# A change to a kernel

A Trainium2 kernel in raw Bass. Each change is traced through the code before it is run; then its result is given, and at the end why.

## The inputs

From the reference program:

~~~python
kernel_name = 'mk_cond_resid_d2_seqx_r8_1b612b'
_drawn_inputs = setup_inputs
def setup_inputs(seed: int=0):
    np.random.seed(seed)
    _w = jnp.asarray
    def _rec_inputs():
        import jax
        import jax.numpy as jnp
        _rk = jax.random.key(seed)
        x = -0.000125 + 0.9999 * jax.random.normal(jax.random.fold_in(_rk, 1), (64, 32, 512), jnp.float32)
        _lenS = 32 - jax.random.randint(jax.random.fold_in(_rk, 7), (64,), 0, max(1, 32 // 4) + 1, jnp.int32)
        _lenS2 = 32 - jax.random.randint(jax.random.fold_in(_rk, 8), (64,), 0, max(1, 32 // 4) + 1, jnp.int32)
        condB_codebook = -0.0625 + 0.715345 * jax.random.normal(jax.random.fold_in(_rk, 11), (64,), jnp.float32)
        itok_B_0_15 = jax.random.randint(jax.random.fold_in(_rk, 12), (64,), 0, 16, jnp.int32)
        return (x, condB_codebook, itok_B_0_15)
    x, condB_codebook, itok_B_0_15 = _rec_inputs()
    def _L0_cond_setup():
        import jax, jax.numpy as jnp
        import numpy as np
        GROUP = 128
        LORA_ALPHA = 32.0
        LORA_RANK = 64
        key = jax.random.key(seed)
        k1, k2, k3, k4 = jax.random.split(key, 4)
        O, I = (512, 512)
        x = jax.random.normal(k1, (4, 256, I), dtype=jnp.float32)
        weight = jax.random.normal(k2, (O, I), dtype=jnp.float32) * 0.02
        wg = weight.reshape(O, I // GROUP, GROUP)
        scale_log = jnp.log(jnp.clip(jnp.max(jnp.abs(wg), axis=2, keepdims=True), 1e-05))
        codebook = jnp.array([-1.0, -0.25, 0.0, 1.0], dtype=jnp.float32)
        lora_A = jax.random.normal(k3, (LORA_RANK, I), dtype=jnp.float32) * 0.02
        lora_B = jax.random.normal(k4, (O, LORA_RANK), dtype=jnp.float32) * 0.02
        return {'x': x, 'weight': weight, 'scale_log': scale_log, 'codebook': codebook, 'lora_A': lora_A, 'lora_B': lora_B}
    _L0_cond_all = _L0_cond_setup()
    _L0_cond_in = {k: v for k, v in _L0_cond_all.items() if k in ('weight', 'scale_log', 'lora_A', 'lora_B')}
    del _L0_cond_all
    def _L1_cond_setup():
        import jax, jax.numpy as jnp
        import numpy as np
        B, C, T = (64, 32, 512)
        S, D = (16, 32)
        key = jax.random.key(seed)
        k1, k2, k3 = jax.random.split(key, 3)
        x = jax.random.normal(k1, (B, C, T), dtype=jnp.float32)
        condition = jax.random.randint(k2, (B,), 0, S, dtype=jnp.int64)
        bound = float(np.sqrt(6.0 / C))
        weights = jax.random.uniform(k3, (S, C, D), dtype=jnp.float32, minval=-bound, maxval=bound)
        return {'x': x, 'condition': condition, 'weights': weights}
    _L1_cond_all = _L1_cond_setup()
    _L1_cond_in = {k: v for k, v in _L1_cond_all.items() if k in ('weights',)}
    del _L1_cond_all
    return {'x': x, 'condB_codebook': condB_codebook, 'itok_B_0_15': itok_B_0_15, 'L0_cond_weight': _L0_cond_in['weight'], 'L0_cond_scale_log': _L0_cond_in['scale_log'], 'L0_cond_lora_A': _L0_cond_in['lora_A'], 'L0_cond_lora_B': _L0_cond_in['lora_B'], 'L1_cond_weights': _L1_cond_in['weights']}
def setup_inputs(seed=0):
    import zlib
    import numpy as np
    out = dict(_drawn_inputs(seed))
    spreads = {}
    factors = {}
    for name, (base, spread) in spreads.items():
        noise = np.random.default_rng([zlib.crc32(name.encode()), seed]).standard_normal(out[name].shape)
        drawn = base * np.exp(spread * noise) if base else spread * noise
        out[name] = jnp.asarray(drawn.astype(out[name].dtype))
    for name, factor in factors.items():
        out[name] = (out[name] * factor).astype(out[name].dtype)
    return out
~~~

## The kernel

This version passes the check below.

~~~python
from contextlib import ExitStack
import concourse.bass as bass
from concourse import mybir
ALU = mybir.AluOpType
ACT = mybir.ActivationFunctionType
F32 = mybir.dt.float32
F32R = mybir.dt.float32r
I32 = mybir.dt.int32
AX_X = mybir.AxisListType.X
P = 128
BIG = 1.5e38
SLOTS = 8
LORA_SCALE = 32.0 / 64.0
LOG2E = 1.4426950408889634
LN2_HI = 0.693359375
LN2_LO = -2.12194440e-4
ROUND = 1.5 * 2.0 ** 23 + 127.0
EXP_COEFFS = [1 / 5040.0, 1 / 720.0, 1 / 120.0, 1 / 24.0, 1 / 6.0, 0.5, 1.0]
def build(nc, x, codebook, tokens, weight, scale_log, lora_a, lora_b, experts, out):
    B, C, T = x.shape
    O, I = weight.shape
    R = lora_a.shape[0]
    L = codebook.shape[0]
    G = scale_log.shape[1]
    NE = experts.shape[0]
    PB = P // C
    RT = B * C // P
    OC = O // P
    IC = I // P
    HALVES = 2
    HO = O // HALVES
    UH = OC // HALVES
    NB_OUT = 3
    STORES = ((4, 4, 4, 4), (4, 4, 4, 2, 1, 1))
    LT = 2
    SHARED_SLOT = SLOTS - 1
    POOL_ADD_AT = (9,11,13)
    POOL_SLOTS = (4, 3)
    PE_UNITS = 1
    KEEP_WARM = (8,0)
    WARM_UP = 10
    Z_FIRST = (15,0,1)
    EARLY = sum(Z_FIRST)
    LATE_HIGH = 11
    TURN_AT = (12,13)
    assert G == IC and T == I and L == 64
    x_rows = x.rearrange("b c t -> (b c) t").rearrange("(r p) t -> p r t", p=P)
    out_rows = out.rearrange("b c t -> (b c) t").rearrange("(r p) t -> p r t", p=P)
    picked_dram = nc.dram_tensor("picked_dram", (B, C * C), F32, kind="Internal").ap()
    with ExitStack() as ctx:
        def sb(name, shape, dt=F32):
            return ctx.enter_context(nc.sbuf_tensor(name, shape, dt))
        def bank(name, shape):
            return ctx.enter_context(nc.psum_tensor(name, shape, F32))
        def sem(name):
            return ctx.enter_context(nc.semaphore(name))
        x_sb = sb("x_sb", [P, RT, T])
        w_sb = sb("w_sb", [P, OC, I])
        la_sb = sb("la_sb", [R, I])
        lb_sb = sb("lb_sb", [P, OC, R])
        slog = sb("slog", [P, OC, G])
        cb_raw = sb("cb_raw", [P, L])
        tok_sb = sb("tok_sb", [B, 1], I32)
        picked = sb("picked", [B, C * C])
        blocks = sb("blocks", [P, RT, P])
        ident = sb("ident", [P, P])
        cb = sb("cb", [P, L])
        half_cb = sb("half_cb", [P, L])
        cbmax = sb("cbmax", [P, 2])
        tree = sb("tree", [P, L + 1])
        used = sb("used", [P, L])
        unused = sb("unused", [P, L])
        level = sb("level", [P, L])
        held = sb("held", [P, L + 1])
        step = sb("step", [P, L])
        step_up = sb("step_up", [P, L])
        key = sb("key", [P, L])
        match = sb("match", [P, SLOTS, L])
        junk = sb("junk", [P, L])
        top = sb("top", [P, SLOTS])
        top_step = sb("top_step", [P, SLOTS])
        base = sb("base", [P, 1])
        count = sb("count", [P, 1])
        count_i = sb("count_i", [P, 1], I32)
        warm_sb = sb("warm_sb", [P, 1])
        NSC = OC * G
        e_x = sb("e_x", [P, NSC])
        e_t = sb("e_t", [P, NSC])
        e_k = sb("e_k", [P, NSC])
        e_r = sb("e_r", [P, NSC])
        e_2k = sb("e_2k", [P, NSC])
        e_p = sb("e_p", [P, 2, NSC])
        scale = sb("scale", [P, OC, G])
        rscale = sb("rscale", [P, OC, G])
        scale_diag = sb("scale_diag", [P, PE_UNITS, G, P])
        lora_sb = sb("lora_sb", [P, I])
        HI = UH * I
        lbt = sb("lbt", [R, O])
        norm = sb("norm", [P, HI])
        jump = sb("jump", [P, SLOTS, HI])
        acc = sb("acc", [P, HI])
        diff = acc
        quant = w_sb
        m_hi = sb("m_hi", [P, IC, O], F32R)
        m_lo = sb("m_lo", [P, IC, O], F32R)
        z_hi = sb("z_hi", [P, RT, IC, P], F32R)
        z_lo = sb("z_lo", [P, RT, IC, P], F32R)
        z_sb = x_sb
        out_sb = x_sb
        delta_ps = bank("delta_ps", [P, UH, I])
        turn_ps = bank("turn_ps", [P, IC, P])
        z_ps = [bank(f"z_ps{i}", [P, IC, P]) for i in range(2)]
        out_ps = bank("out_ps", [P, NB_OUT, 512])
        out_bank = [out_ps[:, k].rearrange("p (i n) -> p i n", i=IC) for k in range(NB_OUT)]
        turn_bank = [turn_ps[:], out_bank[2], turn_ps[:], z_ps[0][:]]
        early_z = [z_ps[0][:], z_ps[1][:], out_bank[0], out_bank[1]]
        def pool_adds(h, s):
            return h * POOL_SLOTS[0] + s - 1
        def z_bank_no(r):
            return r % (4 if r < EARLY else 2)
        lora_in = sem("lora_in")
        slog_in = sem("slog_in")
        cb_in = sem("cb_in")
        tok_in = sem("tok_in")
        w_in = [sem(f"w_in{u}") for u in range(OC)]
        XD = RT // LT
        x_in = [sem(f"x_in{i}") for i in range(XD)]
        picked_in = sem("picked_in")
        gather_started = sem("gather_started")
        blocks_clear = sem("blocks_clear")
        picked_ready = sem("picked_ready")
        pool_step = sem("pool_step")
        ident_ready = sem("ident_ready")
        blocks_ready = sem("blocks_ready")
        lbt_turned = sem("lbt_turned")
        lbt_ready = sem("lbt_ready")
        delta_ready = sem("delta_ready")
        delta_used = sem("delta_used")
        lora_saved = sem("lora_saved")
        picked_out = sem("picked_out")
        scale_ready = sem("scale_ready")
        scale_diag_ready = sem("scale_diag_ready")
        top_matched = sem("top_matched")
        top_step_picked = sem("top_step_picked")
        jump_ready = sem("jump_ready")
        pool_sum_ready = sem("pool_sum_ready")
        quant_ready = sem("quant_ready")
        warm = sem("warm")
        z_copied = sem("z_copied")
        turned = sem("turned")
        m_hi_ready = sem("m_hi_ready")
        m_lo_ready = sem("m_lo_ready")
        z_ready = sem("z_ready")
        z_hi_ready = sem("z_hi_ready")
        z_lo_ready = sem("z_lo_ready")
        out_ready = sem("out_ready")
        out_copied = sem("out_copied")
        stored = sem("stored")
        dve_step = sem("dve_step")
        search_step = sem("search_step")
        block = ctx.enter_context(nc.Block())
        @block.sync
        def _(sp):
            sp.dma_start(tok_sb[:], tokens.rearrange("(b o) -> b o", o=1)).then_inc(tok_in, 16)
            sp.dma_start(slog[:], scale_log.rearrange("(u p) g one -> p u (g one)", p=P)).then_inc(slog_in, 16)
            sp.dma_start(lb_sb[:], lora_b.rearrange("(u p) r -> p u r", p=P)).then_inc(lora_in, 16)
            sp.dma_start(la_sb[:], lora_a).then_inc(lora_in, 16)
            def load_w(u):
                sp.dma_start(w_sb[:, u], weight[u * P:(u + 1) * P]).then_inc(w_in[u], 16)
            def load_x(i):
                rows = slice(i * LT, (i + 1) * LT)
                sp.dma_start(x_sb[:, rows], x_rows[:, rows]).then_inc(x_in[i], 16)
            sp.wait_ge(gather_started, 1)
            load_w(0)
            load_w(1)
            sp.wait_ge(picked_ready, 1)
            sp.dma_start(picked_dram, picked[:]).then_inc(picked_out, 16)
            load_x(0)
            sp.wait_ge(picked_out, 16)
            sp.wait_ge(blocks_clear, 1)
            for q in range(PB):
                sp.dma_start(blocks[q * C:(q + 1) * C, :, q * C:(q + 1) * C],
                             picked_dram.rearrange("(r q) (c d) -> q c r d", q=PB, c=C)[q]
                             ).then_inc(blocks_ready, 16)
            for i in range(1, XD):
                load_x(i)
                if i == XD // 2:
                    load_w(2)
                    load_w(3)
            sent = 0
            for h in range(HALVES):
                r = 0
                for k in STORES[h]:
                    sent += 1
                    sp.wait_ge(out_copied, h * RT + r + k)
                    sp.dma_start(out_rows[:, r:r + k, h * HO:(h + 1) * HO],
                                 out_sb[:, r:r + k, h * HO:(h + 1) * HO]).then_inc(stored, 16)
                    r += k
            sp.wait_ge(stored, 16 * sent)
        @block.gpsimd
        def _(pool):
            nc.gpsimd.memset(ident[:], 0.0).then_inc(pool_step, 1)
            pool.wait_ge(pool_step, 1)
            nc.gpsimd.affine_select(out=ident[:], in_=ident[:], compare_op=ALU.not_equal, fill=1.0, base=0,
                                    pattern=[[-1, P]], channel_multiplier=1).then_inc(ident_ready, 1)
            pool.wait_ge(tok_in, 16)
            nc.gpsimd.indirect_dma_start(picked[:], None, experts.rearrange("e c d -> e (c d)"),
                                         bass.IndirectOffsetOnAxis(ap=tok_sb[:, 0:1], axis=0),
                                         engine_sem=gather_started).then_inc(picked_in, 16)
            nc.gpsimd.memset(blocks[:], 0.0).then_inc(blocks_clear, 1)
            pool.wait_ge(picked_in, 16)
            diagonal = picked[:, 0:C * C:C + 1]
            nc.gpsimd.tensor_scalar(diagonal, diagonal, 1.0, None, ALU.add).then_inc(picked_ready, 1)
            pool.wait_ge(top_matched, 1)
            nc.gpsimd.tensor_tensor(match[:], match[:],
                                    step_up[:].rearrange("p (o l) -> p o l", o=1).broadcast_to([P, SLOTS, L]),
                                    ALU.mult).then_inc(top_step_picked, 1)
            def add_step(h, s):
                pool.wait_ge(jump_ready, h * (POOL_SLOTS[0] + 1) + s + 1)
                if s > 1:
                    pool.wait_ge(pool_sum_ready, pool_adds(h, s))
                place, cols = (s, slice(0, HI)) if s < POOL_SLOTS[h] else (SHARED_SLOT, slice(I, HI))
                nc.gpsimd.tensor_tensor(jump[:, 0, cols], jump[:, 0, cols], jump[:, place, cols], ALU.add
                                        ).then_inc(pool_sum_ready, 1)
            for s in range(1, POOL_SLOTS[0] + 1):
                add_step(0, s)
            for r in range(RT):
                pool.wait_ge(z_copied, r + 1)
                if r >= LATE_HIGH:
                    pool.wait_ge(z_hi_ready, r + 1)
                flat = z_hi[:, r].rearrange("p i n -> p (i n)")
                nc.gpsimd.tensor_tensor(z_lo[:, r].rearrange("p i n -> p (i n)"), z_sb[:, r],
                                        flat.bitcast(F32), ALU.subtract).then_inc(z_lo_ready, 1)
                if r in POOL_ADD_AT:
                    add_step(1, POOL_ADD_AT.index(r) + 1)
        @block.scalar
        def _(act):
            act.dma_start(cb_raw[:], codebook.rearrange("(o l) -> o l", o=1).broadcast_to([P, L])
                          ).then_inc(cb_in, 16)
            act.wait_ge(ident_ready, 1)
            nc.scalar.activation(warm_sb[:], ident[:, 0:1], ACT.Copy).then_inc(warm, 1)
            act.wait_ge(lbt_turned, 1)
            nc.scalar.activation(lbt[:], turn_ps[0:R].rearrange("p a b -> p (a b)"), ACT.Copy,
                                 scale=LORA_SCALE).then_inc(lbt_ready, 1)
            act.wait_ge(scale_ready, 1)
            for u in range(PE_UNITS):
                for g in range(G):
                    nc.scalar.activation(scale_diag[:, u, g], ident[:], ACT.Copy,
                                         scale=scale[:, u, g:g + 1]).then_inc(scale_diag_ready, 1)
            act.wait_ge(delta_ready, UH)
            act.wait_ge(delta_used, 1)
            nc.scalar.activation(lora_sb[:], delta_ps[:, 1], ACT.Copy).then_inc(lora_saved, 1)
            def high_z(r):
                act.wait_ge(z_ready, r + 1)
                bank = early_z[z_bank_no(r)]
                if r < LATE_HIGH:
                    nc.scalar.activation(z_hi[:, r], bank, ACT.Copy).then_inc(z_hi_ready, 1)
                nc.scalar.activation(z_sb[:, r], bank.rearrange("p i n -> p (i n)"), ACT.Copy
                                     ).then_inc(z_copied, 1)
            def late_high(r):
                act.wait_ge(z_copied, r + 1)
                nc.scalar.activation(z_hi[:, r].rearrange("p i n -> p (i n)"), z_sb[:, r], ACT.Copy
                                     ).then_inc(z_hi_ready, 1)
            def high_m(u):
                act.wait_ge(turned, u + 1)
                nc.scalar.activation(m_hi[:, :, u * P:(u + 1) * P], turn_bank[u], ACT.Copy).then_inc(m_hi_ready, 1)
            def copy_out(n):
                h, r = n // RT, n % RT
                act.wait_ge(out_ready, n + 1)
                nc.scalar.activation(out_sb[:, r, h * HO:(h + 1) * HO], out_ps[:, n % NB_OUT, 0:HO],
                                     ACT.Copy).then_inc(out_copied, 1)
            for u in range(UH):
                for r in range(sum(Z_FIRST[:u]), sum(Z_FIRST[:u + 1])):
                    high_z(r)
                high_m(u)
            for r in range(sum(Z_FIRST[:UH]), EARLY):
                high_z(r)
            for r in range(RT):
                if r + EARLY < RT:
                    high_z(r + EARLY)
                copy_out(r)
                if r + LATE_HIGH < RT:
                    late_high(r + LATE_HIGH)
                if r == TURN_AT[0]:
                    high_m(2)
                if r == TURN_AT[1]:
                    high_m(3)
            for n in range(RT, 2 * RT):
                copy_out(n)
        @block.tensor
        def _(pe):
            pe.wait_ge(ident_ready, 1)
            for _ in range(WARM_UP):
                nc.tensor.matmul(delta_ps[:, 0, 0:P], ident[:], ident[:], start=True, stop=True)
            pe.wait_ge(lora_in, 32)
            for u in range(OC):
                last = nc.tensor.transpose(turn_ps[0:R, u, :], lb_sb[:, u, :], ident[:])
            last.then_inc(lbt_turned, 1)
            def delta(u):
                if u == 0:
                    pe.wait_ge(lbt_ready, 1)
                if u == UH:
                    pe.wait_ge(delta_used, 1)
                if u == UH + 1:
                    pe.wait_ge(lora_saved, 1)
                nc.tensor.matmul(delta_ps[:, u % UH], lbt[:, u * P:(u + 1) * P], la_sb[:], start=True,
                                 stop=True).then_inc(delta_ready, 1)
            def make_z(r):
                pe.wait_ge(x_in[r // (RT // XD)], 16)
                if r == 0:
                    pe.wait_ge(blocks_ready, 16 * PB)
                before = [t for t in range(r) if z_bank_no(t) == z_bank_no(r)]
                if before:
                    pe.wait_ge(z_copied, before[-1] + 1)
                for i in range(IC):
                    last = nc.tensor.matmul(early_z[z_bank_no(r)][:, i, :], x_sb[:, r, i * P:(i + 1) * P], blocks[:, r, :],
                                            start=True, stop=True)
                last.then_inc(z_ready, 1)
            def turn(u):
                pe.wait_ge(quant_ready, u + 1)
                if u == 0:
                    pe.wait_ge(scale_diag_ready, PE_UNITS * G)
                if u == 2:
                    pe.wait_ge(m_lo_ready, 1)
                if u == 3:
                    pe.wait_ge(z_copied, RT)
                own = slice(u * P, (u + 1) * P)
                for i in range(IC):
                    chunk = slice(i * P, (i + 1) * P)
                    if u >= PE_UNITS:
                        last = nc.tensor.transpose(turn_bank[u][:, i, :], quant[:, u, chunk], ident[:])
                        continue
                    nc.tensor.matmul(turn_bank[u][:, i, :], quant[:, u, chunk], scale_diag[:, u, i], start=True, stop=False)
                    if i == u:
                        nc.tensor.matmul(turn_bank[u][:, i, :], ident[:], ident[:], start=False, stop=False)
                    last = nc.tensor.matmul(turn_bank[u][:, i, :], la_sb[:, chunk], lbt[:, own], start=False, stop=True)
                last.then_inc(turned, 1)
            def product(n):
                h, r = n // RT, n % RT
                if r == 0:
                    pe.wait_ge(m_hi_ready, (h + 1) * UH)
                    pe.wait_ge(m_lo_ready, (h + 1) * UH)
                if h == 0:
                    pe.wait_ge(z_hi_ready, r + 1)
                    pe.wait_ge(z_lo_ready, r + 1)
                    before = [t for t in range(EARLY) if z_bank_no(t) == 2 + n]
                    if before:
                        pe.wait_ge(z_copied, before[-1] + 1)
                if n >= NB_OUT:
                    pe.wait_ge(out_copied, n - NB_OUT + 1)
                dst = out_ps[:, n % NB_OUT, 0:HO]
                cols = slice(h * HO, (h + 1) * HO)
                k = 0
                for i in range(IC):
                    for zz, mm in ((z_lo, m_hi), (z_hi, m_lo), (z_hi, m_hi)):
                        last = nc.tensor.matmul(dst, zz[:, r, i, :], mm[:, i, cols], start=(k == 0),
                                                stop=(k == 3 * IC - 1))
                        k += 1
                last.then_inc(out_ready, 1)
            delta(0)
            delta(1)
            for _ in range(KEEP_WARM[0]):
                nc.tensor.matmul(out_ps[:, 2, 0:P], ident[:], ident[:], start=True, stop=True)
            delta(2)
            delta(3)
            for _ in range(KEEP_WARM[1]):
                nc.tensor.matmul(out_ps[:, 2, 0:P], ident[:], ident[:], start=True, stop=True)
            make_z(0)
            for r in range(1, Z_FIRST[0]):
                make_z(r)
            turn(0)
            for r in range(Z_FIRST[0], sum(Z_FIRST[:2])):
                make_z(r)
            turn(1)
            for r in range(sum(Z_FIRST[:UH]), EARLY):
                make_z(r)
            for r in range(RT):
                if r + EARLY < RT:
                    make_z(r + EARLY)
                product(r)
                if r == TURN_AT[0]:
                    turn(2)
                if r == TURN_AT[1]:
                    turn(3)
            for n in range(RT, 2 * RT):
                product(n)
        @block.vector
        def _(dve):
            done = [0]
            def run(ins):
                done[0] += 1
                ins.then_inc(dve_step, 1)
                return done[0]
            def need(n):
                dve.wait_ge(dve_step, n)
            V = nc.vector
            dve.wait_ge(slog_in, 16)
            s_in = slog[:].rearrange("p u g -> p (u g)")
            a = run(V.tensor_scalar(e_x[:], s_in, -87.0, 88.0, ALU.max, ALU.min))
            dve.wait_ge(cb_in, 16)
            b = run(V.tensor_reduce(cbmax[:, 0:1], cb_raw[:], AX_X, ALU.max, apply_absolute_value=True))
            need(a)
            a = run(V.tensor_scalar(e_t[:], e_x[:], LOG2E, ROUND, ALU.mult, ALU.add))
            need(b)
            b = run(V.tensor_scalar(cbmax[:, 1:2], cbmax[:, 0:1], 1e-8, None, ALU.max))
            need(a)
            a = run(V.tensor_scalar(e_k[:], e_t[:], ROUND, None, ALU.subtract))
            need(b)
            b = run(V.reciprocal(cbmax[:, 0:1], cbmax[:, 1:2]))
            need(a)
            a = run(V.scalar_tensor_tensor(e_r[:], e_k[:], -LN2_HI, e_x[:], ALU.mult, ALU.add))
            need(b)
            b = run(V.tensor_scalar(cb[:], cb_raw[:], cbmax[:, 0:1], None, ALU.mult))
            need(a)
            a = run(V.scalar_tensor_tensor(e_r[:], e_k[:], -LN2_LO, e_r[:], ALU.mult, ALU.add))
            need(b)
            b = run(V.tensor_scalar(half_cb[:], cb[:], 0.5, None, ALU.mult))
            run(V.tensor_scalar(e_2k[:].bitcast(I32), e_t[:].bitcast(I32), 23, None, ALU.logical_shift_left))
            run(V.memset(tree[:, 0:1], -BIG))
            run(V.memset(tree[:, L:L + 1], BIG))
            run(V.memset(held[:, 0:1], 0.0))
            need(b)
            b = run(V.tensor_tensor(tree[:, 1:L], half_cb[:, 0:L - 1], half_cb[:, 1:L], ALU.add))
            need(a)
            a = run(V.tensor_scalar(e_p[:, 0], e_r[:], EXP_COEFFS[0], None, ALU.mult))
            n_exp = 1
            s = L // 4
            while s >= 1:
                nodes, low, high = tree[:, s:L:2 * s], tree[:, 0:L:2 * s], tree[:, 2 * s:L + 1:2 * s]
                need(b)
                b = run(V.tensor_tensor(nodes, nodes, low, ALU.max))
                need(a)
                a = run(V.scalar_tensor_tensor(e_p[:, n_exp % 2], e_p[:, (n_exp - 1) % 2], EXP_COEFFS[n_exp],
                                               e_r[:], ALU.add, ALU.mult))
                n_exp += 1
                need(b)
                b = run(V.tensor_tensor(nodes, nodes, high, ALU.min))
                s //= 2
            while n_exp < len(EXP_COEFFS):
                need(a)
                a = run(V.scalar_tensor_tensor(e_p[:, n_exp % 2], e_p[:, (n_exp - 1) % 2], EXP_COEFFS[n_exp],
                                               e_r[:], ALU.add, ALU.mult))
                n_exp += 1
            need(b)
            b = run(V.tensor_tensor(used[:], tree[:, 0:L], tree[:, 1:L + 1], ALU.is_lt))
            need(a)
            scale_flat = scale[:].rearrange("p u g -> p (u g)")
            a = run(V.scalar_tensor_tensor(scale_flat, e_p[:, (n_exp - 1) % 2], 1.0, e_2k[:], ALU.add, ALU.mult))
            need(b)
            b = run(V.tensor_scalar(unused[:], used[:], -1.0, 1.0, ALU.mult, ALU.add))
            b2 = run(V.tensor_tensor(level[:], used[:], cb[:], ALU.mult))
            k1 = run(V.tensor_scalar(key[:], used[:], 2 * BIG, -BIG, ALU.mult, ALU.add))
            need(a)
            a = run(V.reciprocal(rscale[:].rearrange("p u g -> p (u g)"), scale_flat))
            dve.sem_inc(scale_ready, 1)
            need(b2)
            b = run(V.tensor_tensor_scan(held[:, 1:L + 1], unused[:], level[:], 0.0, ALU.mult, ALU.add))
            need(k1)
            k1 = run(V.tensor_tensor(key[:], key[:], tree[:, 0:L], ALU.min))
            need(b)
            b = run(V.tensor_tensor(step[:], held[:, 1:L + 1], held[:, 0:L], ALU.subtract))
            need(k1)
            k1 = run(V.max(top[:], key[:]))
            need(b)
            b = run(V.scalar_tensor_tensor(step_up[:], tree[:, 0:L], -BIG, step[:], ALU.is_gt, ALU.mult))
            run(V.scalar_tensor_tensor(junk[:], tree[:, 0:L], -BIG, step[:], ALU.is_equal, ALU.mult,
                                       accum_out=base[:]))
            c = run(V.tensor_reduce(count[:], used[:], AX_X, ALU.add))
            delta_flat = delta_ps[:].rearrange("p u i -> p (u i)")
            used_levels = []
            def half_of_w(h):
                return w_sb[:, h * UH:(h + 1) * UH].rearrange("p u i -> p (u i)")
            def by_scale(flat):
                return flat.rearrange("p (k i) -> p k i", i=I // G)
            def of_groups(scales, h):
                one = scales[:, h * UH:(h + 1) * UH].rearrange("p u (g o) -> p (u g) o", o=1)
                return one.broadcast_to([P, UH * G, I // G])
            def add_lora(h):
                for u in range(h * UH, (h + 1) * UH):
                    dve.wait_ge(w_in[u], 16)
                dve.wait_ge(delta_ready, (h + 1) * UH)
                return run(V.tensor_tensor(half_of_w(h), half_of_w(h), delta_flat, ALU.add))
            def normalize(h, lora_added):
                need(lora_added)
                if h == 0:
                    dve.sem_inc(delta_used, 1)
                return run(V.tensor_tensor(by_scale(norm[:]), by_scale(half_of_w(h)), of_groups(rscale, h),
                                           ALU.mult))
            def quantize(h, normalized):
                need(normalized)
                def step_over(s):
                    return V.tensor_scalar(jump[:, s], norm[:], top[:, s:s + 1], top_step[:, s:s + 1],
                                           ALU.is_gt, ALU.mult)
                for s in range(POOL_SLOTS[h]):
                    step_over(s).then_inc(jump_ready, 1)
                mine = range(POOL_SLOTS[h], SLOTS)
                j = {s: run(step_over(s)) for s in mine[0:3]}
                need(j[mine[1]])
                a = run(V.scalar_tensor_tensor(acc[:], jump[:, mine[0]], base[:, 0:1], jump[:, mine[1]],
                                               ALU.add, ALU.add))
                for s in mine[2:]:
                    if s + 1 in mine:
                        j[s + 1] = run(step_over(s + 1))
                    need(max(j[s], a))
                    cols = slice(0, HI)
                    if s == SHARED_SLOT:
                        dve.sem_inc(jump_ready, 1)
                        cols = slice(0, I)
                    a = run(V.tensor_tensor(acc[:, cols], acc[:, cols], jump[:, s, cols], ALU.add))
                if h == 0:
                    need(levels_counted)
                    used_levels.append(dve.value_load(count_i[0:1, 0:1], min_val=1, max_val=L))
                with dve.If(used_levels[0] > SLOTS + 1):
                    need(a)
                    dve.wait_ge(pool_sum_ready, pool_adds(h, POOL_SLOTS[h] + 1))
                    first = h * (2 * L + 2)
                    V.memset(acc[:], 0.0).then_inc(search_step, 1)
                    with dve.Fori(0, L) as k:
                        V.tensor_scalar(jump[:, 1], norm[:], tree[:, bass.ds(k, 1)], step[:, bass.ds(k, 1)],
                                        ALU.is_gt, ALU.mult).then_inc(search_step, 1)
                        dve.wait_ge(search_step, k * 2 + (first + 2))
                        V.tensor_tensor(acc[:], acc[:], jump[:, 1], ALU.add).then_inc(search_step, 1)
                        dve.wait_ge(search_step, k * 2 + (first + 3))
                    V.memset(jump[:, 0], 0.0).then_inc(search_step, 1)
                    dve.wait_ge(search_step, first + 2 * L + 2)
                need(a)
                for v in range(UH):
                    u = h * UH + v
                    cols = slice(v * I, (v + 1) * I)
                    dve.wait_ge(pool_sum_ready, pool_adds(h, POOL_SLOTS[h] + v))
                    n = run(V.tensor_tensor(acc[:, cols], acc[:, cols], jump[:, 0, cols], ALU.add))
                    need(n)
                    n = run(V.tensor_tensor(diff[:, cols], acc[:, cols], norm[:, cols], ALU.subtract))
                    need(n)
                    if u < PE_UNITS:
                        V.tensor_tensor(quant[:, u], diff[:, cols], norm[:, cols], ALU.add).then_inc(quant_ready, 1)
                        continue
                    n = run(V.tensor_tensor(acc[:, cols], diff[:, cols], norm[:, cols], ALU.add))
                    need(n)
                    lora = lora_sb[:] if u == 1 else delta_ps[:, v]
                    if u == 1:
                        dve.wait_ge(lora_saved, 1)
                    for g in range(G):
                        group = slice(g * P, (g + 1) * P)
                        n = run(V.scalar_tensor_tensor(quant[:, u, group], acc[:, v * I + g * P:v * I + (g + 1) * P],
                                                       scale[:, u, g:g + 1], lora[:, group],
                                                       ALU.mult, ALU.add))
                    need(n)
                    own = quant[:, u, u * P:(u + 1) * P]
                    V.tensor_tensor(own, own, ident[:], ALU.add).then_inc(quant_ready, 1)
            def low_m(u):
                dve.wait_ge(m_hi_ready, u + 1)
                cols = slice(u * P, (u + 1) * P)
                V.tensor_tensor(m_lo[:, :, cols], turn_bank[u], m_hi[:, :, cols].bitcast(F32),
                                ALU.subtract).then_inc(m_lo_ready, 1)
            need(c)
            levels_counted = run(V.tensor_copy(count_i[:], count[:]))
            need(max(k1, b))
            V.tensor_tensor(match[:], top[:].rearrange("p (s o) -> p s o", o=1).broadcast_to([P, SLOTS, L]),
                            key[:].rearrange("p (o l) -> p o l", o=1).broadcast_to([P, SLOTS, L]),
                            ALU.is_equal).then_inc(top_matched, 1)
            lora_added = add_lora(0)
            normalized = normalize(0, lora_added)
            dve.wait_ge(top_step_picked, 1)
            slots_known = run(V.tensor_reduce(top_step[:], match[:], AX_X, ALU.add))
            need(slots_known)
            quantize(0, normalized)
            low_m(0)
            low_m(1)
            quantize(1, normalize(1, add_lora(1)))
            low_m(2)
            low_m(3)
INPUTS = ["x", "condB_codebook", "itok_B_0_15", "L0_cond_weight", "L0_cond_scale_log", "L0_cond_lora_A",
          "L0_cond_lora_B", "L1_cond_weights"]
def kernel(**inputs):
    import numpy as np
    import concourse.bacc as bacc
    from concourse.bass_utils import run_bass_kernel_spmd
    nc = bacc.Bacc("TRN2", target_bir_lowering=False, num_devices=1)
    arrays, args = {}, []
    for name in INPUTS:
        a = np.ascontiguousarray(inputs[name])
        arrays[f"in_{name}"] = a
        args.append(nc.dram_tensor(f"in_{name}", a.shape, mybir.dt.from_np(a.dtype), kind="ExternalInput").ap())
    shape = inputs["x"].shape
    args.append(nc.dram_tensor("out_0", shape, F32, kind="ExternalOutput").ap())
    build(nc, *args)
    r = run_bass_kernel_spmd(nc, [arrays], core_ids=[0])
    return r.results[0]["out_0"]
~~~

## The check

Each version is built for the chip and then run in the instruction-level simulator with its race detector on. The run must end, and the outputs must be finite and agree with the reference within bounds. A version can fail by a data race, a semaphore race, a deadlock, NaN or inf, wrong values, a read of memory that it has not written, or a refusal by the build. The simulator fills memory that was never written with NaN and refuses most reads of bytes that still belong to an earlier tile.

## Change 1, to the kernel above

~~~diff
--- before.py
+++ after.py
@@ -39,10 +39,11 @@
     PE_UNITS = 1
     KEEP_WARM = (8,0)
     WARM_UP = 10
-    Z_FIRST = (15,0,1)
+    Z_FIRST = (14,1,1)
     EARLY = sum(Z_FIRST)
+    M_PARTS = (slice(0, 2), slice(2, 4))
     LATE_HIGH = 11
-    TURN_AT = (12,13)
+    TURN_AT = (12,14)
     assert G == IC and T == I and L == 64
     x_rows = x.rearrange("b c t -> (b c) t").rearrange("(r p) t -> p r t", p=P)
     out_rows = out.rearrange("b c t -> (b c) t").rearrange("(r p) t -> p r t", p=P)
@@ -263,7 +264,9 @@
                                      ).then_inc(z_hi_ready, 1)
             def high_m(u):
                 act.wait_ge(turned, u + 1)
-                nc.scalar.activation(m_hi[:, :, u * P:(u + 1) * P], turn_bank[u], ACT.Copy).then_inc(m_hi_ready, 1)
+                for part in M_PARTS:
+                    nc.scalar.activation(m_hi[:, part, u * P:(u + 1) * P], turn_bank[u][:, part], ACT.Copy
+                                         ).then_inc(m_hi_ready, 1)
             def copy_out(n):
                 h, r = n // RT, n % RT
                 act.wait_ge(out_ready, n + 1)
@@ -321,7 +324,7 @@
                 if u == 0:
                     pe.wait_ge(scale_diag_ready, PE_UNITS * G)
                 if u == 2:
-                    pe.wait_ge(m_lo_ready, 1)
+                    pe.wait_ge(m_lo_ready, len(M_PARTS))
                 if u == 3:
                     pe.wait_ge(z_copied, RT)
                 own = slice(u * P, (u + 1) * P)
@@ -337,9 +340,6 @@
                 last.then_inc(turned, 1)
             def product(n):
                 h, r = n // RT, n % RT
-                if r == 0:
-                    pe.wait_ge(m_hi_ready, (h + 1) * UH)
-                    pe.wait_ge(m_lo_ready, (h + 1) * UH)
                 if h == 0:
                     pe.wait_ge(z_hi_ready, r + 1)
                     pe.wait_ge(z_lo_ready, r + 1)
@@ -352,6 +352,9 @@
                 cols = slice(h * HO, (h + 1) * HO)
                 k = 0
                 for i in range(IC):
+                    for k_part, part in enumerate(M_PARTS):
+                        if r == 0 and i == part.start:
+                            pe.wait_ge(m_lo_ready, ((h + 1) * UH - 1) * len(M_PARTS) + k_part + 1)
                     for zz, mm in ((z_lo, m_hi), (z_hi, m_lo), (z_hi, m_hi)):
                         last = nc.tensor.matmul(dst, zz[:, r, i, :], mm[:, i, cols], start=(k == 0),
                                                 stop=(k == 3 * IC - 1))
@@ -549,10 +552,11 @@
                     own = quant[:, u, u * P:(u + 1) * P]
                     V.tensor_tensor(own, own, ident[:], ALU.add).then_inc(quant_ready, 1)
             def low_m(u):
-                dve.wait_ge(m_hi_ready, u + 1)
                 cols = slice(u * P, (u + 1) * P)
-                V.tensor_tensor(m_lo[:, :, cols], turn_bank[u], m_hi[:, :, cols].bitcast(F32),
-                                ALU.subtract).then_inc(m_lo_ready, 1)
+                for k, part in enumerate(M_PARTS):
+                    dve.wait_ge(m_hi_ready, u * len(M_PARTS) + k + 1)
+                    V.tensor_tensor(m_lo[:, part, cols], turn_bank[u][:, part], m_hi[:, part, cols].bitcast(F32),
+                                    ALU.subtract).then_inc(m_lo_ready, 1)
             need(c)
             levels_counted = run(V.tensor_copy(count_i[:], count[:]))
             need(max(k1, b))
~~~

### Trace

1. The hunks in order.
- `Z_FIRST` (15,0,1) becomes (14,1,1): `make_z(14)` and `high_z(14)` move after `turn(0)` and `high_m(0)`. `EARLY` stays 16.
- New `M_PARTS`: chunks 0:2 and 2:4 of the IC dimension.
- `TURN_AT[1]` goes from 13 to 14, for `turn(3)` and `high_m(3)`.
- `high_m`: one ScalarE copy becomes two, each reading half of `turn_bank[u]`; `m_hi_ready` counts 2 per u.
- `turn(2)`: the `m_lo_ready` wait goes from 1 to 2.
- `product`: the waits on `m_hi_ready` and `m_lo_ready` at r == 0 are removed.
- `product`: new `m_lo_ready` waits at i == 0 and i == 2 when r == 0.
- `low_m`: one VectorE subtract becomes two, each behind its own `m_hi_ready` value; `m_lo_ready` counts 2 per u.

2. Sizes. P=128, IC=4, OC=4, UH=2, RT=16, HO=256. `turn_ps` is [128,4,128] fp32, 2048 bytes per partition, which is one bank. `out_bank[2]` and `z_ps[0]` are one bank each as well. Part 0 is bytes 0–1023 of the bank and part 1 is bytes 1024–2047, both on all 128 partitions. No allocation changes.

3. Counts. `m_hi_ready` reaches 1,2 for u=0, then 3,4, then 5,6, then 7,8. `low_m(u)` waits `u*2 + k + 1`: 1,2 / 3,4 / 5,6 / 7,8. Each value names the copy of the same (u, part). `m_lo_ready` follows the same numbering. Each semaphore has a single incrementing engine, and the Trainium skill, "PSUM — Partial Sum Buffer", gives the ScalarE and VectorE queues as strict FIFO. The numbering is consistent.

4. The removed waits in `product`. These were `m_hi_ready >= (h+1)*2` and `m_lo_ready >= (h+1)*2`. The new value is `((h+1)*2 - 1)*2 + k_part + 1`.
- h=0: 3 at i=0 and 4 at i=2.
- h=1: 7 at i=0 and 8 at i=2.

At h=0, i=0,1 the matmuls read `m_hi` and `m_lo` at `[:, 0:2, 0:256]`, written by (u0, part 0) and (u1, part 0), which are increments 1 and 3. At i=2,3 they need increments 2 and 4. Is `m_hi` still covered without its own wait? The subtract giving `m_lo_ready` = 3 ran behind `dve.wait_ge(m_hi_ready, 3)`, and the one giving 4 behind `m_hi_ready >= 4`. The chain through VectorE covers `m_hi`. The same holds at h=1 with 7 and 8. Rows r > 0 follow those waits on the PE queue.

A wait now falls between matmuls of one accumulation group. The names `k_part` and `part` leave `k` untouched, so `start` and `stop` stay at k=0 and k=11. These reads are ordered.

5. `turn(2)` overwrites `turn_ps`. It waits `m_lo_ready >= 2`, meaning both subtracts for u=0 are complete. Each of them followed its ScalarE copy, so all four readers of the bank are done. The rescaled constant closes this.

6. Schedule change on the banks. With EARLY=16, `z_bank_no(r)` = r % 4. `make_z(14)` uses `out_bank[0]` and waits `z_copied >= 11` (t=10). ScalarE order: `high_z(0..13)`, `high_m(0)`, `high_z(14)`, `high_m(1)`, `high_z(15)`. PE order: `make_z(0..13)`, `turn(0)`, `make_z(14)`, `turn(1)`, `make_z(15)`. The two orders match, so no cycle forms here.
- `product(0)` waits `z_copied >= 15` and `product(1)` waits `z_copied >= 16`.
- `turn(1)` writes `out_bank[2]`, and `product(2)` overwrites it after the PE wait `m_lo_ready >= 4` in `product(0)`, which covers all readers of u=1.

Both reuses stay guarded.

7. `TURN_AT[1]` = 14. PE runs `product(14)`, `turn(3)`, `product(15)`. ScalarE runs `copy_out(14)`, `high_m(3)`, `copy_out(15)`. `turn(3)` needs `quant_ready >= 4` and `z_copied >= 16`. VectorE reaches those `quant_ready` increments inside `quantize(1, ...)`, before `low_m(2)`. That needs `pool_sum_ready` up to `pool_adds(1, 4)` = 7. Counting the Pool adds: 4 for h=0, then three at r = 9, 11, 13, giving 7.

The Pool step at r=13 needs `z_hi_ready >= 14`, from `late_high(13)` after `copy_out(2)`, which is long before `product(14)`. `product(16)` waits `m_lo_ready >= 7`, reached after `high_m(3)`. Every wait can be met, and no deadlock appears.

8. The split readers of one bank. In the passing version, VectorE's only read of `turn_bank[u]` stood behind `m_hi_ready >= u + 1`, the completion of ScalarE's whole-bank read. Does the new code keep the two engines apart? Take u=0.
- ScalarE issues `activation(m_hi[:, 0:2, 0:128], turn_ps[:, 0:2])`, raising `m_hi_ready` to 1.
- It then issues `activation(m_hi[:, 2:4, 0:128], turn_ps[:, 2:4])` with no wait between the two.
- VectorE passes `dve.wait_ge(m_hi_ready, 1)` and reads `turn_ps[:, 0:2]`.

VectorE has nothing else to do at this point. `turn(0)` needs `quant_ready >= 1`, and VectorE still has u=1 to finish before `low_m(0)`, so for u=0 the timing may separate them. No semaphore does, though: VectorE's part 0 read is ordered only after ScalarE's part 0 read. The opening sentence of this paragraph is therefore too strong for u=0. It holds for u=1, where `quant_ready` = 2 is VectorE's last act in `quantize(0)`. After `low_m(0)`, VectorE sits at `m_hi_ready >= 3` while `turn(1)` and the copy run. It then starts reading `out_bank[2][:, 0:2]` at the moment ScalarE starts `out_bank[2][:, 2:4]`. The same happens at u=3 on `z_ps[0]`.

9. Is read beside read on disjoint columns a fault? The PSUM page cited in step 3 states that any two different engines on one bank and quadrant raise `PSUM_COLLISION`. It includes a ScalarE read with a VectorE read, and disjoint columns of the bank. It also states that colliding readers mostly get wrong data. Both accesses span all four quadrants of the same bank. The unordered pair is VectorE's read of part 0 and ScalarE's read of part 1, for each of u = 0..3. No line orders them, so this is a PSUM bank conflict.

10. Other new accesses. VectorE's part 0 subtract reads `m_hi[:, 0:2, cols]` while ScalarE writes `m_hi[:, 2:4, cols]`. These are disjoint SBUF bytes, 2048 bytes per chunk apart. Each subtract has one PSUM input and one SBUF input, which is legal. All sliced operands keep dim 0 as the partition dim. The two subtracts write disjoint parts of `m_lo` and do not read each other's output.

11. Weighing. The counts, the data dependencies and the bank reuses close in steps 3–7 and 10. The one open fault is the pair in steps 8–9. It is unordered on every schedule from u=0 onward, and it overlaps in time at u=1 and u=3. How the detector treats two reads of different bytes in one bank is not among the printed lines; if it compared bytes only, the version would pass. The forecast rests on the hardware rule: a data race in the form of a PSUM bank conflict between `high_m` and `low_m`, first at `turn_ps`.

Verdict before the run: it fails with a data race (chance of passing: 27 in 100).

### Result

The version failed with a data race.

~~~text
PsumBankConflict: PSUM bank conflict (core 0): DVE READ(turn_ps) and the earlier Activation READ(turn_ps) both use PSUM bank 2, partitions 0-31, and nothing orders them: the earlier instruction is Activation instruction #35 and engine DVE is only synchronized with Activation instructions through #34.
Prior Instruction I-226 : ACT Activation out=[dt.float32r@m_hi_set+1024:[[2048, 128], [512, 2], [1, 128]]] in=[dt.float32@turn_ps_set+256:[[512, 128], [1, 256]], 0, 1, 0] func=ActivationFunctionType.Copy  update:S[m_hi_ready]++1
Current Instruction I-1098 : DVE TensorTensor wait:S[m_hi_ready]>=1 out=[dt.float32r@m_lo_set:[[2048, 128], [512, 2], [1, 128]]] in=[dt.float32@turn_ps_set:[[512, 128], [1, 256]], dt.float32@m_hi_set:[[2048, 128], [512, 2], [1, 128]]] op=AluOpType.subtract  update:S[m_lo_ready]++1
~~~

## Trying a fix

Steps 8 and 9 found this. Activation #35 is I-226, the `turn_ps` part 1 copy; DVE's I-1098 waits `m_hi_ready>=1`, which covers only #34. The repair must put both copies of each u before `low_m`'s first bank read; the shared wait does so for every u.

~~~diff
--- before.py
+++ after.py
@@ -555,5 +555,5 @@
                 cols = slice(u * P, (u + 1) * P)
                 for k, part in enumerate(M_PARTS):
-                    dve.wait_ge(m_hi_ready, u * len(M_PARTS) + k + 1)
+                    dve.wait_ge(m_hi_ready, (u + 1) * len(M_PARTS))
                     V.tensor_tensor(m_lo[:, part, cols], turn_bank[u][:, part], m_hi[:, part, cols].bitcast(F32),
                                     ALU.subtract).then_inc(m_lo_ready, 1)
~~~

The wait becomes 2, 4, 6, 8, the count after both copies of each u, so ScalarE has left the bank before either subtract. `m_lo_ready` keeps its numbering, and `product` may still start on part 0 after 3 or 7. No copy waits for its own subtract, so no new cycle appears. The remaining risk is a fault hidden behind the first, in the moved `turn(3)` or the wait inside the accumulation group; the recounted waits leave that small. Chance of passing: 93 in 100.

The patched version passed the check.

The run confirms that this wait clears the reported conflict and that no fault hidden behind it fails the check; the patched version was not run on a chip. It cures the fault. "The repair must put both copies" first is false: ordering the part 1 copy after the part 0 subtract would also serve. Given up is overlap of those two. `high_m`'s first increment now has no wait of its own, so its split could be merged.

## Why change 1 failed

The deciding rule comes from the Trainium skill, "PSUM — Partial Sum Buffer": two engines on one bank and quadrant at the same time collide, read against read and disjoint columns included. Before the change, `dve.wait_ge(m_hi_ready, u + 1)` stood behind ScalarE's single whole-bank read and protected the subtract.

On a chip, harm would come whenever the reads overlap: that page reports an error status and mostly wrong data for colliding readers. The runs do not show at which u they would overlap.

The trace in hindsight. Steps 8 and 9 decided it.

One statement is false. Step 8 says "VectorE has nothing else to do at this point"; at u=0 it still has v=1 of `quantize(0, ...)` before `low_m(0)`. The step withdrew this itself.

Step 11's "it overlaps in time at u=1 and u=3", like the end of step 8 on which it rests, is a guess on timing; the message names one pair, on `turn_ps`, and reports missing order, not observed overlap.

The result settles step 11's doubt: the check reports two reads of different bytes in one bank and quadrant. The trace named no second fault, and the patched version's run showed none.

To carry over. When a whole-bank PSUM read is split into parts with a semaphore increment per part, check that another engine's accesses to that bank are ordered against every part that shares a quadrant with them, most simply by having its first access wait for the last part. Disjoint columns and read-only access do not separate two engines within one bank and quadrant.
